# Expert stage and last feed-forward stage: deeper load ring, expert stores moved to the GpSimd queue, longer unrolls and wider pipeline lags

A Trainium2 kernel in raw Bass, reviewed for correctness before it was run.

## The reference

~~~python
import numpy as np
import jax
import jax.numpy as jnp
def _softmax(x, axis=-1):
    return jax.nn.softmax(x, axis=axis)
def _gelu(x):
    return jax.nn.gelu(x, approximate=True)
def _silu(x):
    return jax.nn.silu(x)
def _sigmoid(x):
    return jax.nn.sigmoid(x)
def _layernorm(x, axis=-1, eps=1e-05):
    m = jnp.mean(x, axis=axis, keepdims=True)
    v = jnp.var(x, axis=axis, keepdims=True)
    return (x - m) / jnp.sqrt(v + eps)
def _scatter_add(tgt, idx, src, axis=0):
    return tgt.at[idx].add(src)
def _segment_sum(src, seg, n):
    return jax.ops.segment_sum(src, seg, n)
kernel_name = 'mk_adj_ffn_d2_adj_r2_6aa6e4'
def setup_inputs(seed: int=0):
    np.random.seed(seed)
    _w = jnp.asarray
    def _rec_inputs():
        import jax
        import jax.numpy as jnp
        _gk = jax.random.key(seed)
        x = -0.0002928 + 1 * jax.random.normal(jax.random.fold_in(_gk, 1), (8, 1024, 128), jnp.float32)
        _a = jax.random.bernoulli(jax.random.fold_in(_gk, 2), 0.0078125, (8, 1024, 1024))
        _a = jnp.logical_or(_a, jnp.swapaxes(_a, -1, -2))
        _a = jnp.logical_or(_a, jnp.eye(1024, dtype=bool))
        _af = _a.astype(jnp.float32)
        _af = _af * jax.random.uniform(jax.random.fold_in(_gk, 3), (8, 1024, 1024), jnp.float32, 0.05, 1)
        adj = _af
        return (x, adj)
    x, adj = _rec_inputs()
    def _L0_gnn_setup():
        import jax, jax.numpy as jnp
        import numpy as np
        B, N, D, H = (8, 1024, 128, 512)
        RMS_EPS = 1e-06
        def _rmsnorm(h, w, eps=RMS_EPS):
            var = jnp.mean(jnp.square(h), axis=-1, keepdims=True)
            return h * jax.lax.rsqrt(var + eps) * w
        key = jax.random.key(seed)
        ks = jax.random.split(key, 5)
        x = jax.random.normal(ks[0], (B, N, D), dtype=jnp.float32)
        adjacency = jax.random.uniform(ks[1], (B, N, N), dtype=jnp.float32)
        epsilon = jnp.zeros((), dtype=jnp.float32)
        W1 = jax.random.normal(ks[2], (D, H), dtype=jnp.float32) * (1.0 / np.sqrt(D))
        b1 = jnp.zeros((H,), dtype=jnp.float32)
        rms_weight = jnp.ones((H,), dtype=jnp.float32)
        W2 = jax.random.normal(ks[3], (H, D), dtype=jnp.float32) * (1.0 / np.sqrt(H))
        b2 = jnp.zeros((D,), dtype=jnp.float32)
        return {'x': x, 'adjacency': adjacency, 'epsilon': epsilon, 'W1': W1, 'b1': b1, 'rms_weight': rms_weight, 'W2': W2, 'b2': b2}
    _L0_gnn_all = _L0_gnn_setup()
    _L0_gnn_in = {k: v for k, v in _L0_gnn_all.items() if k in ('epsilon', 'W1', 'b1', 'rms_weight', 'W2', 'b2')}
    del _L0_gnn_all
    def _L0_ffn_setup():
        import jax, jax.numpy as jnp
        import numpy as np
        E = 8
        K = 2
        D = 128
        H = 256
        DOUT = 128
        EPS = 1e-05
        key = jax.random.key(seed)
        ks = jax.random.split(key, 9)
        s = 0.02
        return {'x': jax.random.normal(ks[0], (4, 4096, D), jnp.float32), 'gamma': 1.0 + 0.05 * jax.random.normal(ks[1], (D,), jnp.float32), 'beta': 0.05 * jax.random.normal(ks[2], (D,), jnp.float32), 'Wr': 0.01 * jax.random.normal(ks[3], (D, E), jnp.float32), 'br': jnp.zeros((E,), jnp.float32), 'W1': s * jax.random.normal(ks[4], (E, D, H), jnp.float32), 'b1': s * jax.random.normal(ks[5], (E, H), jnp.float32), 'W2': s * jax.random.normal(ks[6], (E, H, DOUT), jnp.float32), 'b2': s * jax.random.normal(ks[7], (E, DOUT), jnp.float32)}
    _L0_ffn_all = _L0_ffn_setup()
    _L0_ffn_in = {k: v for k, v in _L0_ffn_all.items() if k in ('gamma', 'beta', 'Wr', 'br', 'W1', 'b1', 'W2', 'b2')}
    del _L0_ffn_all
    def _L1_gnn_setup():
        import jax, jax.numpy as jnp
        import numpy as np
        LN_EPS = 1e-05
        key = jax.random.key(seed)
        k1, k2, k3, k4 = jax.random.split(key, 4)
        B, N, F, O = (8, 1024, 128, 128)
        x = jax.random.normal(k1, (B, N, F), dtype=jnp.float32)
        adj = jax.random.uniform(k2, (B, N, N), dtype=jnp.float32)
        gamma = jnp.ones((F,), jnp.float32)
        beta = jnp.zeros((F,), jnp.float32)
        W_self = jax.random.normal(k3, (F, O), dtype=jnp.float32) * (1.0 / np.sqrt(F))
        W_neigh = jax.random.normal(k4, (F, O), dtype=jnp.float32) * (1.0 / np.sqrt(F))
        return {'x': x, 'adj': adj, 'gamma': gamma, 'beta': beta, 'W_self': W_self, 'W_neigh': W_neigh}
    _L1_gnn_all = _L1_gnn_setup()
    _L1_gnn_in = {k: v for k, v in _L1_gnn_all.items() if k in ('gamma', 'beta', 'W_self', 'W_neigh')}
    del _L1_gnn_all
    def _L1_ffn_setup():
        import jax, jax.numpy as jnp
        import numpy as np
        B, T, IN_DIM = (64, 128, 128)
        HID, OUT_DIM = (256, 128)
        N_LAYERS, N_EXPERTS, N_SHARED = (2, 16, 1)
        key = jax.random.key(seed)
        ks = jax.random.split(key, 10)
        s = 0.02
        x = jax.random.normal(ks[0], (B, T, IN_DIM), dtype=jnp.float32)
        route_id = jax.random.randint(ks[1], (B,), 0, N_EXPERTS)
        Wi = jax.random.normal(ks[2], (HID, IN_DIM), dtype=jnp.float32) * s
        bi = jnp.zeros((HID,), dtype=jnp.float32)
        Wr = jax.random.normal(ks[3], (N_LAYERS, N_EXPERTS, HID, HID), dtype=jnp.float32) * s
        br = jax.random.normal(ks[4], (N_LAYERS, N_EXPERTS, HID), dtype=jnp.float32) * s
        Ws = jax.random.normal(ks[5], (N_LAYERS, N_SHARED, HID, HID), dtype=jnp.float32) * s
        bs = jax.random.normal(ks[6], (N_LAYERS, N_SHARED, HID), dtype=jnp.float32) * s
        Wo = jax.random.normal(ks[7], (OUT_DIM, HID), dtype=jnp.float32) * s
        bo = jnp.zeros((OUT_DIM,), dtype=jnp.float32)
        return {'x': x, 'route_id': route_id, 'Wi': Wi, 'bi': bi, 'Wr': Wr, 'br': br, 'Ws': Ws, 'bs': bs, 'Wo': Wo, 'bo': bo}
    _L1_ffn_all = _L1_ffn_setup()
    _L1_ffn_in = {k: v for k, v in _L1_ffn_all.items() if k in ('route_id', 'Wi', 'bi', 'Wr', 'br', 'Ws', 'bs', 'Wo', 'bo')}
    del _L1_ffn_all
    return {'x': x, 'adj': adj, 'L0_gnn_epsilon': _L0_gnn_in['epsilon'], 'L0_gnn_W1': _L0_gnn_in['W1'], 'L0_gnn_b1': _L0_gnn_in['b1'], 'L0_gnn_rms_weight': _L0_gnn_in['rms_weight'], 'L0_gnn_W2': _L0_gnn_in['W2'], 'L0_gnn_b2': _L0_gnn_in['b2'], 'L0_ffn_gamma': _L0_ffn_in['gamma'], 'L0_ffn_beta': _L0_ffn_in['beta'], 'L0_ffn_Wr': _L0_ffn_in['Wr'], 'L0_ffn_br': _L0_ffn_in['br'], 'L0_ffn_W1': _L0_ffn_in['W1'], 'L0_ffn_b1': _L0_ffn_in['b1'], 'L0_ffn_W2': _L0_ffn_in['W2'], 'L0_ffn_b2': _L0_ffn_in['b2'], 'L1_gnn_gamma': _L1_gnn_in['gamma'], 'L1_gnn_beta': _L1_gnn_in['beta'], 'L1_gnn_W_self': _L1_gnn_in['W_self'], 'L1_gnn_W_neigh': _L1_gnn_in['W_neigh'], 'L1_ffn_route_id': _L1_ffn_in['route_id'], 'L1_ffn_Wi': _L1_ffn_in['Wi'], 'L1_ffn_bi': _L1_ffn_in['bi'], 'L1_ffn_Wr': _L1_ffn_in['Wr'], 'L1_ffn_br': _L1_ffn_in['br'], 'L1_ffn_Ws': _L1_ffn_in['Ws'], 'L1_ffn_bs': _L1_ffn_in['bs'], 'L1_ffn_Wo': _L1_ffn_in['Wo'], 'L1_ffn_bo': _L1_ffn_in['bo']}
def reference(x, adj, L0_gnn_epsilon, L0_gnn_W1, L0_gnn_b1, L0_gnn_rms_weight, L0_gnn_W2, L0_gnn_b2, L0_ffn_gamma, L0_ffn_beta, L0_ffn_Wr, L0_ffn_br, L0_ffn_W1, L0_ffn_b1, L0_ffn_W2, L0_ffn_b2, L1_gnn_gamma, L1_gnn_beta, L1_gnn_W_self, L1_gnn_W_neigh, L1_ffn_route_id, L1_ffn_Wi, L1_ffn_bi, L1_ffn_Wr, L1_ffn_br, L1_ffn_Ws, L1_ffn_bs, L1_ffn_Wo, L1_ffn_bo):
    import jax
    import jax.numpy as jnp
    def _L0_gnn_ref(x, adjacency, epsilon, W1, b1, rms_weight, W2, b2):
        import jax, jax.numpy as jnp
        import numpy as np
        B, N, D, H = (8, 1024, 128, 512)
        RMS_EPS = 1e-06
        def _rmsnorm(h, w, eps=RMS_EPS):
            var = jnp.mean(jnp.square(h), axis=-1, keepdims=True)
            return h * jax.lax.rsqrt(var + eps) * w
        neighbor_sum = jnp.einsum('bnm,bmd->bnd', adjacency, x)
        agg = epsilon * x + neighbor_sum
        h = jnp.einsum('bnd,dh->bnh', agg, W1) + b1
        h = jax.nn.silu(_rmsnorm(h, rms_weight))
        out = jnp.einsum('bnh,hd->bnd', h, W2) + b2
        return out
    def _L0_ffn_ref(x, gamma, beta, Wr, br, W1, b1, W2, b2):
        import jax, jax.numpy as jnp
        import numpy as np
        E = 8
        K = 2
        D = 128
        H = 256
        DOUT = 128
        EPS = 1e-05
        mu = jnp.mean(x, axis=-1, keepdims=True)
        var = jnp.mean(jnp.square(x - mu), axis=-1, keepdims=True)
        xn = (x - mu) * jax.lax.rsqrt(var + EPS) * gamma + beta
        logits = jnp.einsum('bsd,de->bse', xn, Wr) + br
        top_vals, top_idx = jax.lax.top_k(logits, K)
        w = jax.nn.softmax(top_vals, axis=-1)
        w_full = jnp.einsum('bsk,bske->bse', w, jax.nn.one_hot(top_idx, E, dtype=w.dtype))
        y = jnp.zeros(x.shape[:-1] + (DOUT,), x.dtype)
        for e in range(E):
            h = jax.nn.gelu(jnp.einsum('bsd,dh->bsh', xn, W1[e]) + b1[e], approximate=False)
            y_e = jnp.einsum('bsh,hd->bsd', h, W2[e]) + b2[e]
            y = y + y_e * w_full[..., e, None]
        return y
    def _L1_gnn_ref(x, adj, gamma, beta, W_self, W_neigh):
        import jax, jax.numpy as jnp
        import numpy as np
        LN_EPS = 1e-05
        mu = jnp.mean(x, axis=-1, keepdims=True)
        var = jnp.mean(jnp.square(x - mu), axis=-1, keepdims=True)
        xn = (x - mu) * jax.lax.rsqrt(var + LN_EPS) * gamma + beta
        d_out = jnp.sum(adj, axis=1)
        d_in = jnp.sum(adj, axis=2)
        s_out = jnp.where(d_out != 0, jax.lax.rsqrt(d_out), 0.0)
        s_in = jnp.where(d_in != 0, jax.lax.rsqrt(d_in), 0.0)
        A_norm = s_out[:, :, None] * adj * s_in[:, None, :]
        eye = jnp.eye(adj.shape[1], dtype=adj.dtype)
        L = eye[None, :, :] - A_norm
        neighbor = jnp.einsum('bij,bjf->bif', L, xn)
        pre = xn @ W_self + neighbor @ W_neigh
        return jax.nn.softplus(pre)
    def _L1_ffn_ref(x, route_id, Wi, bi, Wr, br, Ws, bs, Wo, bo):
        import jax, jax.numpy as jnp
        import numpy as np
        B, T, IN_DIM = (64, 128, 128)
        HID, OUT_DIM = (256, 128)
        N_LAYERS, N_EXPERTS, N_SHARED = (2, 16, 1)
        flat = x.reshape(-1, x.shape[-1])
        n_tok = flat.shape[0]
        route = jnp.repeat(route_id, n_tok // route_id.shape[0])
        h = jax.nn.relu(flat @ Wi.T + bi)
        n_layers, n_experts = (Wr.shape[0], Wr.shape[1])
        for l in range(n_layers):
            shared = (jnp.einsum('nd,shd->snh', h, Ws[l]) + bs[l][:, None, :]).mean(axis=0)
            routed = jnp.zeros_like(h)
            for e in range(n_experts):
                ye = h @ Wr[l, e].T + br[l, e]
                routed = routed + jnp.where((route == e)[:, None], ye, 0.0)
            h = jax.nn.relu(shared + routed + h)
        out = h @ Wo.T + bo
        return out.reshape(*x.shape[:-1], out.shape[-1])
    x = x + _L0_gnn_ref(_layernorm(x, axis=-1), adj, L0_gnn_epsilon, L0_gnn_W1, L0_gnn_b1, L0_gnn_rms_weight, L0_gnn_W2, L0_gnn_b2)
    x = x + _L0_ffn_ref(_layernorm(x, axis=-1), L0_ffn_gamma, L0_ffn_beta, L0_ffn_Wr, L0_ffn_br, L0_ffn_W1, L0_ffn_b1, L0_ffn_W2, L0_ffn_b2)
    x = x + _L1_gnn_ref(_layernorm(x, axis=-1), adj, L1_gnn_gamma, L1_gnn_beta, L1_gnn_W_self, L1_gnn_W_neigh)
    x = x + _L1_ffn_ref(_layernorm(x, axis=-1), L1_ffn_route_id, L1_ffn_Wi, L1_ffn_bi, L1_ffn_Wr, L1_ffn_br, L1_ffn_Ws, L1_ffn_bs, L1_ffn_Wo, L1_ffn_bo)
    return x
_drawn_inputs = setup_inputs
def setup_inputs(seed=0):
    import zlib
    import numpy as np
    out = dict(_drawn_inputs(seed))
    spreads = {'L0_gnn_b1': (0.0, 0.382),
     'L0_gnn_rms_weight': (1.0, 0.2),
     'L0_gnn_b2': (0.0, 0.1),
     'L0_ffn_br': (0.0, 0.343),
     'L1_gnn_gamma': (1.0, 0.2),
     'L1_gnn_beta': (0.0, 0.396),
     'L1_ffn_bi': (0.0, 0.623),
     'L1_ffn_bo': (0.0, 0.304)}
    factors = {'L0_ffn_gamma': 8.0,
     'L0_ffn_beta': 8.0,
     'L0_ffn_Wr': 4.419,
     'L0_ffn_W1': 2.977,
     'L0_ffn_b1': 8.0,
     'L0_ffn_W2': 2.909,
     'L0_ffn_b2': 6.242,
     'L1_ffn_Wr': 4.471,
     'L1_ffn_br': 8.0,
     'L1_ffn_Ws': 4.571,
     'L1_ffn_bs': 8.0}
    for name, (base, spread) in spreads.items():
        noise = np.random.default_rng([zlib.crc32(name.encode()), seed]).standard_normal(out[name].shape)
        drawn = base * np.exp(spread * noise) if base else spread * noise
        out[name] = jnp.asarray(drawn.astype(out[name].dtype))
    for name, factor in factors.items():
        out[name] = (out[name] * factor).astype(out[name].dtype)
    return out
~~~

## The kernel before

This version passed the check below.

Parts that the change does not touch are left out, as marked.

~~~python
from contextlib import ExitStack
import concourse.bass as bass
from concourse import mybir
ALU = mybir.AluOpType
ACT = mybir.ActivationFunctionType
F32 = mybir.dt.float32
F16 = mybir.dt.float16
BF16 = mybir.dt.bfloat16
I32 = mybir.dt.int32
U32 = mybir.dt.uint32
AX_X = mybir.AxisListType.X
P = 128
B, N, D = 8, 1024, 128
T = B * N // P
TB = N // P
H0 = 512
HC = H0 // P
E, HE = 8, 256
HB = HE // P
TS = 256
NT = (2 * B * N + E * (TS - 1)) // TS
CAP = B * N + TS
L1, E1 = 2, 16
LN_EPS = 1e-5
RMS_EPS = 1e-6
WSCALE = 16.0
UA = 2 * TB
LAG_A = 13
UD = 4
LAG_D = 5
class Tile:
    def __init__(self, base, j, unroll):
        self.n = base * unroll + j
        self.s = j % unroll
        self.g = base * (unroll // TB) + j // TB if unroll >= TB else None
        self.base, self.j = base, j
def lagged(eng, emit, total, unroll, lag):
    def at(step):
        return lambda k: Tile(0, step - k, unroll) if 0 <= step - k < total else None
    first, loops = -(-lag // unroll), total // unroll
    for step in range(first * unroll):
        emit(at(step))
    with eng.Fori(first, loops) as base:
        for j in range(unroll):
            emit(lambda k: Tile(base, j - k, unroll))
    for step in range(loops * unroll, total + lag):
        emit(at(step))
def at_least(eng, sem, n):
    if not isinstance(n, int) or n > 0:
        eng.wait_ge(sem, n)
def settled(eng, started):
    eng.wait_ge(started, 1)
def row(t, i):
    return t[:, i] if isinstance(i, int) else t[:, bass.ds(i, 1)].rearrange("p a b -> p (a b)")
def build(nc, inp, out, stages="ARBCD"):
    with ExitStack() as ctx:
        def sb(name, shape, dt=F32):
            return ctx.enter_context(nc.sbuf_tensor(name, shape, dt))
        def sem(name):
            return ctx.enter_context(nc.semaphore(name))
        ps = ctx.enter_context(nc.psum_tensor("ps", [P, 8, 512], F32))
        x = sb("x", [P, T, D])
        adjT = sb("adjT", [P, 2, TB, N])
        ident = sb("ident", [P, P])
        ident16 = sb("ident16", [P, P], F16)
        tri = sb("tri", [P, P], BF16)
        ones = sb("ones", [P, P], BF16)
# ... lines 68 to 80 left out
        gcol = sb("gcol", [P, 3])
        ew1 = sb("ew1", [P, E * 2, HE], F16)
        ew2 = sb("ew2", [P, E, HB * D])
        eb1 = sb("eb1", [P, E * HB])
        eb2 = sb("eb2", [P, E, D])
        rw_f = sb("rw_f", [P, 2, E])
        rw = sb("rw", [P, 2, E], F16)
        rb = sb("rb", [P, TB, E])
        lng = sb("lng", [P, 2, D])
# ... lines 90 to 103 left out
        rank = sb("rank", [P, T, E])
        etab = sb("etab", [1, NT], I32)
        btable = sb("btable", [1, NT], I32)
        back = sb("back", [P, T, 2], U32)
        WORK = 10800
        work = sb("work", [P, WORK])
        def carver():
            at = [0]
            def carve(shape, dt=F32):
# ... lines 113 to 121 left out
                names = " ".join("abcd"[:len(shape)])
                return a.rearrange(f"p ({names}) -> p {names}", **dict(zip("abcd", shape)))
            return carve
        xs_rows = nc.dram_tensor("expert_rows", [E * CAP + TS, 2 * D], F16, kind="Internal").ap()
        y_rows = nc.dram_tensor("expert_out", [NT * TS, D], F32, kind="Internal").ap()
# ... lines 127 to 207 left out
        r_hi = sem("r_hi")
        r_lo = sem("r_lo")
        r_tr = sem("r_tr")
        r_zt = sem("r_zt")
        r_lg = sem("r_lg")
        r_pick = sem("r_pick")
        r_cum = sem("r_cum")
        r_pos = sem("r_pos")
        r_slot = sem("r_slot")
        r_scat = sem("r_scat")
        r_vc = sem("r_vc")
        r_pc = sem("r_pc")
        r_cnt = sem("r_cnt")
        r_tab = sem("r_tab")
        r_pad = sem("r_pad")
        b_load = [sem(f"b_load{k}") for k in range(3)]
        b_tr = sem("b_tr")
        b_zt = sem("b_zt")
        b_h = sem("b_h")
        b_gelu = sem("b_gelu")
        b_y = sem("b_y")
        b_out = sem("b_out")
        b_store = [sem(f"b_store{k}") for k in range(3)]
        in_ap = inp
        wr = carver()
        z = wr([TB, D])
        zhl = wr([TB, 2 * D], F16)
        zT = wr([TB, 2, P], F16)
        bnR = wr([TB, 6])
        mvR = wr([TB, 2])
        scR = wr([TB])
# ... lines 239 to 255 left out
        pad = wr([2, E], U32)
        zrow = wr([2 * D], F16)
        iota_t = wr([NT])
        over = wr([NT, E])
        part = wr([NT, E])
        e_f = wr([NT])
        b_f = wr([NT])
        wr2 = carver()
        wh = wr2([T, E])
# ... lines 265 to 279 left out
        CONST = [
# ... lines 281 to 298 left out
        def stage_r_dve(dve):
            V = nc.vector
            dve.wait_ge(s_x, T)
            V.memset(zrow, 0.0).then_inc(r_zero, 1)
            CH = 5
            with dve.Fori(0, B) as g:
                base = g * CH
                xg = x[:, bass.ds(g * TB, TB), :]
                for i in range(TB):
                    bn = V.bn_stats(bnR[:, i], xg[:, i])
                bn.then_inc(r_vc, 1)
                dve.wait_ge(r_vc, base + 1)
                settled(dve, s_const)
                for i in range(TB):
# ... lines 313 to 322 left out
                V.scalar_tensor_tensor(logit, ps[:, 2, 0:TB * E].rearrange("p (t e) -> p t e", e=E), 1.0 / WSCALE,
                                       rb[:], ALU.mult, ALU.add).then_inc(r_vc, 1)
                dve.wait_ge(r_vc, base + 2)
                settled(dve, s_const)
                for i in range(TB):
                    mx = V.max(top[:, i], logit[:, i])
                mx.then_inc(r_vc, 1)
                dve.wait_ge(r_vc, base + 3)
                V.tensor_tensor(gap[:, bass.ds(g * TB, TB)], top[:, :, 1], top[:, :, 0], ALU.subtract)
                for i in range(TB):
                    mi = V.max_index(topi[:, i], top[:, i], logit[:, i])
                mi.then_inc(r_vc, 1)
                dve.wait_ge(r_vc, base + 4)
                V.tensor_copy(topf, topi[:, :, 0:2]).then_inc(r_vc, 1)
                dve.wait_ge(r_vc, base + 5)
                oh = onehot[:, bass.ds(g * TB, TB), :, :]
                for k in range(2):
# ... lines 340 to 380 left out
            V.tensor_reduce(e_f[0:1], over[0:1], AX_X, ALU.add)
            link(V.tensor_tensor(part[0:1], over[0:1], tiles_e[0:1].unsqueeze(1).to_broadcast([1, NT, E]), ALU.mult))
            link(V.tensor_reduce(b_f[0:1], part[0:1], AX_X, ALU.add))
            link(V.tensor_tensor(b_f[0:1], it, b_f[0:1], ALU.subtract))
            link(V.tensor_scalar(b_f[0:1], b_f[0:1], float(TS), None, ALU.mult))
            link(V.scalar_tensor_tensor(b_f[0:1], e_f[0:1], float(CAP), b_f[0:1], ALU.mult, ALU.add))
            V.tensor_scalar(btable[:], b_f[0:1], float(E * CAP), None, ALU.min)
            link(V.tensor_scalar(etab[:], e_f[0:1], float(E - 1), None, ALU.min))
            V.engine_nop().then_inc(r_tab, 1)
            link(V.tensor_scalar(first_r, first_t[:, 0:E], float(TS), None, ALU.mult))
            dve.wait_ge(r_scat, B * 2 * TB * 16)
            link(V.tensor_tensor(wh, rank[:], first_r.unsqueeze(1).to_broadcast([P, T, E]), ALU.add))
# ... lines 393 to 397 left out
        def stage_r_pool(pool):
            G = nc.gpsimd
            pool.wait_ge(s_x, T)
            G.memset(cum[:, 0], 0.0).then_inc(r_pc, 1)
            CH = TB + 3
            with pool.Fori(0, B) as g:
                base = g * CH + 1
                pool.wait_ge(r_stats, g + 1)
                settled(pool, s_const)
                G.tensor_scalar(mvR[:, :, 1], mvR[:, :, 1], 1.0 + LN_EPS, LN_EPS * LN_EPS, ALU.mult, ALU.add).then_inc(r_pc, 1)
                pool.wait_ge(r_pc, base + 1)
                G.tensor_tensor(scR, mvR[:, :, 1], mhalf[:, 0:TB], ALU.pow).then_inc(r_sc, 1)
                pool.wait_ge(r_pick, g + 1)
                for t in range(TB):
                    G.tensor_tensor(cum[:, t + 1], cum[:, t], pick[:, t], ALU.add).then_inc(r_pc, 1)
                    pool.wait_ge(r_pc, base + 2 + t)
                    settled(pool, s_const)
                G.tensor_copy(cum16, cum[:, 0:TB]).then_inc(r_pc, 1)
                pool.wait_ge(r_pc, base + TB + 2)
                settled(pool, s_const)
                G.tensor_copy(cum[:, 0], cum[:, TB]).then_inc(r_pc, 1)
                pool.wait_ge(r_pc, base + TB + 3)
                settled(pool, s_const)
                G.engine_nop().then_inc(r_cum, 1)
                pool.wait_ge(r_slot, g + 1)
                settled(pool, s_const)
                for t in range(TB):
                    for k in range(2):
                        G.indirect_dma_start(xs_rows, bass.IndirectOffsetOnAxis(slot[:, k, t:t + 1], 0),
                                             zhl[:, t, :], None).then_inc(r_scat, 16)
            pool.wait_ge(r_pos, B)
            settled(pool, s_const)
            G.tensor_copy(cum16[:, 0], cum[:, 0]).then_inc(r_cum, 1)
            pool.wait_ge(r_zero, 1)
            for s in range(TS // P):
                G.dma_start(xs_rows[E * CAP + s * P:E * CAP + (s + 1) * P, :], zrow).then_inc(r_padded, 16)
            pool.wait_ge(r_pad, 1)
            for s in range(TS // P):
                for e in range(E):
                    G.indirect_dma_start(xs_rows, bass.IndirectOffsetOnAxis(pad[:, s, e:e + 1], 0), zrow, None).then_inc(r_padded, 16)
        SCATTERED = 16 * B * 2 * TB
        PADDED = 16 * TS // P * (E + 1)
        def stage_r_act(act):
            S = nc.scalar
            act.wait_ge(s_x, T)
            with act.Fori(0, B) as g:
# ... lines 444 to 446 left out
                act.wait_ge(r_tr, g + 1)
                S.copy(zT.rearrange("p t s q -> p (t s q)"), ps[:, 0:2].rearrange("p a b -> p (a b)").bitcast(F16)).then_inc(r_zt, 1)
        def stage_r_pe(pe):
            M = nc.tensor
            pe.wait_ge(s_x, T)
            tr = ps[:, 0:2].rearrange("p a b -> p (a b)").bitcast(F16).rearrange("p (t s q) -> p t s q", t=TB, s=2)
            with pe.Fori(0, B) as g:
                pe.wait_ge(r_lo, g + 1)
# ... lines 455 to 457 left out
                mm.then_inc(r_tr, 1)
                pe.wait_ge(r_zt, g + 1)
                for t in range(TB):
                    for n, (a, b) in enumerate(((0, 0), (1, 0), (0, 1))):
                        mm = M.matmul(ps[:, 2, t * E:(t + 1) * E], zT[:, t, a], rw[:, b], start=(n == 0), stop=(n == 2))
                mm.then_inc(r_lg, 1)
                pe.wait_ge(r_pick, g + 1)
                pos = ps[:, 3, 0:TB * E]
                M.matmul(pos, tri[:], pick16.rearrange("p t e -> p (t e)"), start=True, stop=False)
                pe.wait_ge(r_cum, g + 1)
                M.matmul(pos, ones[:], cum16.rearrange("p t e -> p (t e)"), start=False, stop=True).then_inc(r_pos, 1)
            pe.wait_ge(r_cum, B + 1)
            pe.wait_ge(r_slot, B)
            M.matmul(ps[:, 3, 0:E], ones[:], cum16[:, 0], start=True, stop=True).then_inc(r_cnt, 1)
        wb = carver()
        zin = wb([3, TS // P, 2 * D], F16)
        zTb = wb([2, 2, TS], F16)
        hT = wb([2, HB, TS])
        yo = wb([3, TS // P, D])
        UB = 6
        def stage_b_sp(sp):
            sp.wait_ge(r_tab, 1)
            sp.wait_ge(r_scat, SCATTERED)
            sp.wait_ge(r_padded, PADDED)
            sp.wait_ge(r_back, 1)
            def load(t, s):
                b = s % 3
                at_least(sp, b_tr, t - 2)
                row0 = sp.value_load(btable[0:1, bass.ds(t, 1)], min_val=0, max_val=E * CAP)
                sp.dma_start(zin[:, b], xs_rows[bass.ds(row0, TS), :].rearrange("(s p) c -> p s c", p=P)).then_inc(b_load[b], 16)
            def store(t, s):
                b = s % 3
                sp.wait_ge(b_out, t + 1)
                sp.dma_start(y_rows[bass.ds(t * TS, TS), :].rearrange("(s p) c -> p s c", p=P), yo[:, b]).then_inc(b_store[b], 16)
            def emit(tile):
                if t := tile(0):
                    load(t.n, t.s)
                if t := tile(3):
                    store(t.n, t.s)
            lagged(sp, emit, NT, UB, 3)
        def stage_b_pe(pe):
            M = nc.tensor
            pe.wait_ge(r_tab, 1)
            pe.wait_ge(s_const2, 16 * len(CONST2))
            def emit(tile):
                if t := tile(0):
                    b = t.s % 3
                    pe.wait_ge(b_load[b], loads_of(t))
                    at_least(pe, b_zt, t.n - 1)
                    tr = ps[:, t.s % 2].bitcast(F16)[:, 0:2 * TS].rearrange("p (h q) -> p h q", h=2)
                    for s in range(TS // P):
                        for h in range(2):
                            mm = M.transpose(tr[:, h, s * P:(s + 1) * P], zin[:, b, s, h * D:(h + 1) * D], ident16[:])
                    mm.then_inc(b_tr, 1)
                if t := tile(1):
                    e = pe.value_load(etab[0:1, bass.ds(t.n, 1)], min_val=0, max_val=E - 1)
                    pe.wait_ge(b_zt, t.n + 1)
                    at_least(pe, b_gelu, t.n - 1)
                    for c in range(HB):
                        for n, (a, w) in enumerate(((0, 0), (0, 1), (1, 0))):
                            mm = M.matmul(ps[:, 2 + t.s % 2, c * TS:(c + 1) * TS],
                                          ew1[:, bass.ds(e * 2 + w, 1), c * P:(c + 1) * P].rearrange("p a b -> p (a b)"),
                                          zTb[:, t.s % 2, a], start=(n == 0), stop=(n == 2))
                    mm.then_inc(b_h, 1)
                if t := tile(2):
                    e = pe.value_load(etab[0:1, bass.ds(t.n, 1)], min_val=0, max_val=E - 1)
                    pe.wait_ge(b_gelu, t.n + 1)
                    at_least(pe, b_out, t.n - 1)
                    for s in range(TS // P):
                        for c in range(HB):
                            mm = M.matmul(ps[:, 4 + t.s % 2, s * D:(s + 1) * D], hT[:, t.s % 2, c, s * P:(s + 1) * P],
                                          ew2[:, bass.ds(e, 1), c * D:(c + 1) * D].rearrange("p a b -> p (a b)"),
                                          start=(c == 0), stop=(c == HB - 1))
                    mm.then_inc(b_y, 1)
            lagged(pe, emit, NT, UB, 2)
        def stage_b_act(act):
            S = nc.scalar
            act.wait_ge(r_tab, 1)
            act.wait_ge(r_back, 1)
            def emit(tile):
                if t := tile(1):
                    e = act.value_load(etab[0:1, bass.ds(t.n, 1)], min_val=0, max_val=E - 1)
                    act.wait_ge(b_h, t.n + 1)
                    at_least(act, b_y, t.n - 1)
                    for c in range(HB):
                        ge = S.activation(hT[:, t.s % 2, c], ps[:, 2 + t.s % 2, c * TS:(c + 1) * TS], ACT.Gelu,
                                          bias=eb1[:, bass.ds(e * HB + c, 1)], scale=1.0 / WSCALE)
                    ge.then_inc(b_gelu, 1)
            lagged(act, emit, NT, UB, 1)
        def stage_b_dve(dve):
            V = nc.vector
            def emit(tile):
                if t := tile(0):
                    dve.wait_ge(b_tr, t.n + 1)
                    at_least(dve, b_h, t.n - 1)
                    V.tensor_copy(zTb[:, t.s % 2].rearrange("p h q -> p (h q)"), ps[:, t.s % 2].bitcast(F16)[:, 0:2 * TS]).then_inc(b_zt, 1)
                if t := tile(2):
                    e = dve.value_load(etab[0:1, bass.ds(t.n, 1)], min_val=0, max_val=E - 1)
                    dve.wait_ge(b_y, t.n + 1)
                    if not (isinstance(t.n, int) and t.n < 3):
                        dve.wait_ge(b_store[t.s % 3], loads_of(t) - 16)
                    V.tensor_tensor(yo[:, t.s % 3], ps[:, 4 + t.s % 2, 0:2 * D].rearrange("p (s d) -> p s d", d=D),
                                    eb2[:, bass.ds(e, 1), :].to_broadcast([P, TS // P, D]), ALU.add).then_inc(b_out, 1)
            lagged(dve, emit, NT, UB, 2)
        def loads_of(t):
            return 16 * (t.n // 3 + 1) if isinstance(t.n, int) else t.base * (16 * UB // 3) + 16 * (t.j // 3 + 1)
        wc = carver()
        yg = wc([2, TB, 2, D])
        xnC = wc([2, TB, D])
        xsC = wc([2, TB, D])
        qC = wc([2, D])
        qxT = wc([2, 2 * D])
        soft = wc([TB, D])
        junkC = wc([N], BF16)
        bnC = wc([TB, 6])
        mvC = wc([TB, 2])
        rsC = wc([TB])
        dout = wc([2, TB])
        zero_d = wc([TB])
        nso = wc([2, TB])
        gexp = wc([T])
        places = wc([2, TB, 2], U32)
        gden = wc([T])
        FRONT, MAIN = TB, 2 * TB
        LAG_C = MAIN + 15
        def graph_loads(t):
            return (t.g - (t.s // TB)) // 2 + 1 if isinstance(t.n, int) else t.base + t.j // UA + 1
        def stage_c_sp(sp):
            sp.wait_ge(s_agg, T)
# ... lines 587 to 590 left out
        def stage_c_sp_loop(sp):
            with sp.Fori(1, B // 2) as bb:
                for p in range(2):
                    sp.wait_ge(c_agg, (bb * 2 + p - 1) * TB)
                    sp.wait_ge(c_dout, (bb * 2 + p - 1) * TB)
                    sp.dma_start(adjT[:, p], in_ap["adjT"][bass.ds(bb * 2 + p, 1)].rearrange("g p m n -> (g p) m n")).then_inc(c_adj[p], 16)
        def b_is_over(eng):
            eng.wait_ge(b_out, NT)
            for k in range(3):
                eng.wait_ge(b_store[k], 16 * len(range(k, NT, 3)))
        def stage_c_pool(pool):
            G = nc.gpsimd
# ... lines 603 to 614 left out
            def emit(tile):
                if t := tile(0):
                    par, i = t.s // TB, t.s % TB
                    if i == 0:
                        at_least(pool, c_comb, t.g - 1)
                        settled(pool, s_const)
                        G.tensor_copy(places[:, par], back[:, bass.ds(t.n, TB), :]).then_inc(c_places, 1)
                        pool.wait_ge(c_places, t.g + 1)
                        settled(pool, s_const)
                    for k in range(2):
                        G.indirect_dma_start(yg[:, par, i, k, :], None, y_rows,
                                             bass.IndirectOffsetOnAxis(places[:, par, i, k:k + 1], 0)).then_inc(c_gath[par], 16)
                if (t := tile(FRONT)) and t.s % TB == 3:
# ... lines 628 to 632 left out
                if (t := tile(MAIN)) and t.s % TB == 0:
# ... lines 634 to 644 left out
                    G.tensor_tensor(nso[:, par], nso[:, par], zero_d, ALU.mult).then_inc(c_nso, 1)
            lagged(pool, emit, T, UA, LAG_C)
        def stage_c_dve(dve):
            V = nc.vector
# ... lines 649 to 664 left out
            def emit(tile):
                if t := tile(FRONT):
                    par, i = t.s // TB, t.s % TB
                    tiles = [t.n - i + k for k in range(TB)]
                    if i < 2:
# ... lines 670 to 673 left out
                        for k in range(TB):
                            ins = V.scalar_tensor_tensor(row(x, tiles[k]), yg[:, par, k, i], gw[:, i, bass.ds(tiles[k], 1)],
                                                         row(x, tiles[k]), ALU.mult, ALU.add)
                        ins.then_inc(c_v0 if i == 0 else c_comb, 1)
                    elif i == 2:
                        dve.wait_ge(c_comb, t.g + 1)
# ... lines 680 to 715 left out
                if (t := tile(MAIN + 14)) and t.s % TB == 0:
                    b0 = 4 + 2 * (t.s // TB)
                    dve.wait_ge(c_ln, t.g + 1)
                    V.scalar_tensor_tensor(soft.rearrange("p t d -> p (t d)"), ps[:, b0:b0 + 2].rearrange("p a b -> p (a b)"), 0.0,
                                           soft.rearrange("p t d -> p (t d)"), ALU.max, ALU.add).then_inc(c_sp, 1)
                if (t := tile(MAIN + 15)) and t.s % TB == 0:
                    dve.wait_ge(c_sp, t.g + 1)
# ... lines 723 to 725 left out
        def stage_c_act(act):
            S = nc.scalar
            b_is_over(act)
            S.activation(gexp, gap[:], ACT.Exp).then_inc(c_gexp, 1)
            def emit(tile):
# ... lines 731 to 750 left out
                if (t := tile(MAIN + 13)) and t.s % TB == 0:
                    act.wait_ge(c_exp, t.g + 1)
                    S.activation(sf, sf, ACT.Ln, bias=1.0).then_inc(c_ln, 1)
            lagged(act, emit, T, UA, LAG_C)
        def stage_c_pe(pe):
            M = nc.tensor
            b_is_over(pe)
            def emit(tile):
# ... lines 759 to 772 left out
                if t := tile(MAIN + 2):
# ... lines 774 to 779 left out
                    M.matmul(o, qxT[:, t.s % 2, D:2 * D], wsn[:, 1], start=False, stop=True).then_inc(c_pre, 1)
            lagged(pe, emit, T, UA, LAG_C)
        wd = carver()
        zD = wd([2, D])
# ... lines 784 to 794 left out
        def stage_d_out(sp):
            with sp.Fori(0, T // UD) as b:
                sp.wait_ge(d_x, (b + 1) * UD)
                sp.dma_start(out[:, bass.ds(b * UD, UD), :], x[:, bass.ds(b * UD, UD), :]).then_inc(s_out, 16)
            sp.wait_ge(s_out, 16 * (T // UD))
        def stage_d_dve(dve):
            V = nc.vector
            dve.wait_ge(c_x, B)
            wrv = [adjT[:, l].rearrange("p a b -> p (a b)").rearrange("p (e c h) -> p e c h", e=E1, c=HB) for l in range(L1)]
            def emit(tile):
                if t := tile(0):
                    V.bn_stats(bnD[:, t.s % 2], row(x, t.n)).then_inc(d_bn, 1)
                    dve.wait_ge(d_bn, t.n + 1)
                    settled(dve, s_const)
                    V.bn_aggr(mvD[:, t.s % 4], bnD[:, t.s % 2]).then_inc(d_stats, 1)
                if t := tile(1):
                    dve.wait_ge(d_rs, t.n + 1)
                    at_least(dve, d_tr, t.n - 1)
                    V.tensor_scalar(zD[:, t.s % 2], row(x, t.n), mvD[:, t.s % 4, 0:1], rsD[:, t.s % 4:t.s % 4 + 1],
                                    ALU.subtract, ALU.mult).then_inc(d_z, 1)
                for l in range(L1):
                    if t := tile(2 + l):
                        e = dve.value_load(route[0:1, bass.ds(t.n, 1)], min_val=0, max_val=E1 - 1)
                        if isinstance(t.n, int):
                            dve.wait_ge(d_wr[l], 16)
                        at_least(dve, d_h[l + 1], t.n - 1)
                        V.tensor_tensor(weff[l][:, t.s % 2], wrv[l][:, bass.ds(e, 1)].rearrange("p a c h -> p (a c) h"),
                                        ws[:, l * HB:(l + 1) * HB], ALU.add).then_inc(d_weff[l], 1)
                if t := tile(5):
                    dve.wait_ge(d_o, t.n + 1)
                    V.tensor_tensor(row(x, t.n), row(x, t.n), ps[:, 6 + t.s % 2, 0:D], ALU.add).then_inc(d_x, 1)
            lagged(dve, emit, T, UD, LAG_D)
        def stage_d_pool(pool):
            G = nc.gpsimd
            pool.wait_ge(c_x, B)
            def emit(tile):
                if t := tile(0):
                    pool.wait_ge(d_stats, t.n + 1)
                    at_least(pool, d_z, t.n - 3)
                    settled(pool, s_const)
                    G.tensor_scalar(mvD[:, t.s % 4, 1:2], mvD[:, t.s % 4, 1:2], LN_EPS, None, ALU.add).then_inc(d_pv, 1)
                    pool.wait_ge(d_pv, t.n + 1)
                    G.tensor_tensor(rsD[:, t.s % 4:t.s % 4 + 1], mvD[:, t.s % 4, 1:2], mhalf[:, 0:1], ALU.pow).then_inc(d_rs, 1)
            lagged(pool, emit, T, UD, LAG_D)
        def stage_d_act(act):
            S = nc.scalar
            act.wait_ge(c_x, B)
            def emit(tile):
                if t := tile(1):
                    act.wait_ge(d_tr, t.n + 1)
                    at_least(act, d_h[0], t.n - 1)
                    S.copy(zTD[:, t.s % 2], ps[:, 0, 0:P]).then_inc(d_zt, 1)
                for l in range(L1 + 1):
                    if t := tile(2 + l):
                        if l:
                            e = act.value_load(route[0:1, bass.ds(t.n, 1)], min_val=0, max_val=E1 - 1)
                        act.wait_ge(d_h[l], t.n + 1)
                        at_least(act, d_h[l + 1] if l < L1 else d_o, t.n - 1)
                        for c in range(HB):
                            src = (ps[:, 1, c * P:(c + 1) * P] if l == 0 else
                                   ps[:, 2 * l + t.s % 2, c * P:(c + 1) * P])
                            bias = bi[:, c:c + 1] if l == 0 else btab[:, (l - 1) * HB + c, bass.ds(e, 1)]
                            ins = S.activation(hD[l][:, t.s % 2, c * P:(c + 1) * P], src, ACT.Relu, bias=bias)
                        ins.then_inc(d_r[l], 1)
            lagged(act, emit, T, UD, LAG_D)
        def stage_d_pe(pe):
            M = nc.tensor
            pe.wait_ge(c_x, B)
            def emit(tile):
                if t := tile(1):
                    pe.wait_ge(d_z, t.n + 1)
                    at_least(pe, d_zt, t.n)
                    M.transpose(ps[:, 0, 0:P], zD[:, t.s % 2], ident[:]).then_inc(d_tr, 1)
                if t := tile(2):
                    pe.wait_ge(d_zt, t.n + 1)
                    at_least(pe, d_r[0], t.n)
                    for c in range(HB):
                        mm = M.matmul(ps[:, 1, c * P:(c + 1) * P], wi[:, c * P:(c + 1) * P],
                                      zTD[:, t.s % 2], start=True, stop=True)
                    mm.then_inc(d_h[0], 1)
                for l in range(L1):
                    if t := tile(3 + l):
                        pe.wait_ge(d_weff[l], t.n + 1)
                        pe.wait_ge(d_r[l], t.n + 1)
                        at_least(pe, d_r[l + 1], t.n - 1)
                        for c in range(HB):
                            for k in range(HB):
                                mm = M.matmul(ps[:, 2 + 2 * l + t.s % 2, c * P:(c + 1) * P], weff[l][:, t.s % 2, k, c * P:(c + 1) * P],
                                              hD[l][:, t.s % 2, k * P:(k + 1) * P], start=(k == 0), stop=(k == HB - 1))
                        mm.then_inc(d_h[l + 1], 1)
                if t := tile(5):
                    pe.wait_ge(d_r[L1], t.n + 1)
                    at_least(pe, d_x, t.n - 1)
                    o = ps[:, 6 + t.s % 2, 0:D]
                    for k in range(HB):
                        M.matmul(o, hD[L1][:, t.s % 2, k * P:(k + 1) * P], wo[:, k], start=(k == 0), stop=False)
                    M.matmul(o, ones[0:3, :], rows[:, H0 + D:H0 + 2 * D], start=False, stop=True).then_inc(d_o, 1)
            lagged(pe, emit, T, UD, LAG_D)
        @block.sync
        def _(sp):
            for dst, name in CONST:
                sp.dma_start(dst, in_ap[name]).then_inc(s_const, 16)
            half = 2 * TB
            sp.dma_start(x[:, 0:half, :], in_ap["x"][:, 0:half, :]).then_inc(s_x0, 16)
            sp.dma_start(x[:, half:T, :], in_ap["x"][:, half:T, :]).then_inc(s_x1, 16)
            def load(g, p, first):
                if not first:
                    sp.wait_ge(s_agg, (g - 1) * TB)
                sp.dma_start(adjT[:, p], in_ap["adjT"][bass.ds(g, 1)].rearrange("g p m n -> (g p) m n")).then_inc(s_adj[p], 16)
            load(0, 0, True)
            load(1, 1, True)
            with sp.Fori(1, B // 2) as bb:
                load(bb * 2, 0, False)
                load(bb * 2 + 1, 1, False)
            for dst, name in CONST2:
                sp.dma_start(dst, in_ap[name]).then_inc(s_const2, 16)
            if "R" in stages:
                stage_r_sp(sp)
            if "C" in stages:
                stage_c_sp(sp)
            if "B" in stages:
                stage_b_sp(sp)
            if "C" in stages:
                stage_c_sp_loop(sp)
            if stages[-1] == "C":
                sp.wait_ge(c_x, B)
                sp.dma_start(out, x[:]).then_inc(s_out, 16)
                sp.wait_ge(s_out, 16)
            if "D" in stages:
                stage_d_sp(sp)
                stage_d_out(sp)
            if stages[-1] in "ARB":
                sp.wait_ge(s_x, T)
                sp.dma_start(out, x[:]).then_inc(s_out, 16)
                sp.wait_ge(s_out, 16)
        @block.vector
        def _(dve):
# ... lines 932 to 936 left out
            V = nc.vector
# ... lines 938 to 967 left out
            def emit(tile):
# ... lines 969 to 978 left out
                if t := tile(0):
                    dve.wait_ge(s_x1 if not isinstance(t.n, int) else s_x0, 16)
                    V.bn_stats(bnA, row(x, t.n)).then_inc(s_vc, 1)
                    dve.wait_ge(s_vc, t.n + 1)
                    settled(dve, s_const)
                    V.bn_aggr(mvA[:, t.s % 4, :], bnA).then_inc(s_stats, 1)
                if t := tile(9):
                    dve.wait_ge(s_agg, t.n + 1)
                    at_least(dve, s_aggt, t.n - 1)
                    V.scalar_tensor_tensor(agg_sb[:, t.s % 2], xn[:, t.s, 0:D], epsx[:, 0:1], ps[:, t.s % 2, 0:D],
                                           ALU.mult, ALU.add)
                    V.tensor_copy(din[:, bass.ds(t.n, 1)], ps[:, t.s % 2, D:D + 1]).then_inc(s_aggv, 1)
                if t := tile(13):
                    dve.wait_ge(s_y, t.n + 1)
                    V.tensor_tensor(row(x, t.n), row(x, t.n), ps[:, 6 + t.s % 2, 0:D], ALU.add).then_inc(s_x, 1)
            lagged(dve, emit, T, UA, LAG_A)
            if "R" in stages:
                stage_r_dve(dve)
            if "B" in stages:
                stage_b_dve(dve)
            if "C" in stages:
                stage_c_dve(dve)
            if "D" in stages:
                stage_d_dve(dve)
        @block.gpsimd
        def _(pool):
            G = nc.gpsimd
# ... lines 1006 to 1008 left out
            def emit(tile):
# ... lines 1010 to 1016 left out
                if t := tile(0):
# ... lines 1018 to 1021 left out
                    pool.wait_ge(s_pc, pool_count(t, 0))
                    G.tensor_tensor(rsA[:, t.s % 4, 0:1], mvA[:, t.s % 4, 1:2], mhalf[:, 0:1], ALU.pow).then_inc(s_rstd, 1)
            def pool_count(t, lag):
                if lag == 11:
                    n = t.n + 11
                    if isinstance(t.n, int):
                        return t.n + 1 + min(n, T)
                    return t.n + 1 + n
                n = t.n
                if isinstance(n, int):
                    return n + 1 + max(0, n - 11 + 1)
                return n + 1 + n - 10
            lagged(pool, emit, T, UA, LAG_A)
            if "R" in stages:
                stage_r_pool(pool)
            if "C" in stages:
                stage_c_pool(pool)
            if "D" in stages:
                stage_d_pool(pool)
        @block.scalar
        def _(act):
            S = nc.scalar
            def emit(tile):
                if t := tile(11):
                    act.wait_ge(s_u, t.n + 1)
                    at_least(act, s_st, t.n - 1)
                    S.activation(su[:, t.s % 2], u[:, t.s % 2], ACT.Silu).then_inc(s_silu, 1)
                if t := tile(10):
                    act.wait_ge(s_aggt, t.n + 1)
                    at_least(act, s_h, t.n - 1)
                    S.copy(aggT[:, t.s % 2], ps[:, 2, 0:D]).then_inc(s_aggc, 1)
# ... lines 1053 to 1055 left out
                if t := tile(11):
                    act.wait_ge(s_st, t.n + 1)
                    at_least(act, s_y, t.n - 1)
                    S.copy(sT[:, t.s % 2], ps[:, 5]).then_inc(s_stc, 1)
            lagged(act, emit, T, UA, LAG_A)
            if "R" in stages:
                stage_r_act(act)
            if "B" in stages:
                stage_b_act(act)
            if "C" in stages:
                stage_c_act(act)
            if "D" in stages:
                stage_d_act(act)
        @block.tensor
        def _(pe):
            M = nc.tensor
# ... lines 1072 to 1077 left out
            def emit(tile):
# ... lines 1079 to 1103 left out
                if t := tile(12):
# ... lines 1105 to 1109 left out
                    M.matmul(ps[:, 6 + t.s % 2, 0:D], ones[0:3, :], rows[:, H0:H0 + D], start=False, stop=True).then_inc(s_y, 1)
            lagged(pe, emit, T, UA, LAG_A)
            if "R" in stages:
                stage_r_pe(pe)
            if "B" in stages:
                stage_b_pe(pe)
            if "C" in stages:
                stage_c_pe(pe)
            if "D" in stages:
                stage_d_pe(pe)
_OUTS = [((B, N, D), "float32")]
def kernel(**inputs):
# ... lines 1122 to 1127 left out
    arrays = {
# ... lines 1129 to 1132 left out
        "c_iota": rep(np.tile(np.arange(E, dtype=np.float32), TB)),
        "c_ecap": rep(np.tile(np.arange(E, dtype=np.float32) * CAP, TB)),
# ... lines 1135 to 1143 left out
    arrays |= {
# ... lines 1145 to 1148 left out
        "rb": rep(np.tile(f("L0_ffn_br"), TB)),
# ... lines 1150 to 1164 left out
    for name, a in arrays.items():
        a = np.ascontiguousarray(a)
        data[f"in_{name}"] = a
        aps[name] = nc.dram_tensor(f"in_{name}", a.shape, _mybir.dt.from_np(a.dtype), kind="ExternalInput").ap()
    out = nc.dram_tensor("out_0", (P, T, D), F32, kind="ExternalOutput").ap()
# ... lines 1170 to 1174 left out
~~~

## The change

The expert stage gets six input slots instead of three, so that loads run further ahead. Its output stores move from the sync queue to the GpSimd queue, so a store that waits for its data no longer holds back the next load. Both the expert loop and the last feed-forward loop are unrolled further (12 and 16 tiles) to pay for fewer loop back-edges. In the last stage the hand-overs of `zD` from DVE to PE and of the output from PE to DVE each get a full step of slack, raising the lag from 5 to 7.

~~~diff
--- before.py
+++ after.py
@@ -25,10 +25,10 @@
 RMS_EPS = 1e-6
 WSCALE = 16.0
 UA = 2 * TB
 LAG_A = 13
-UD = 4
-LAG_D = 5
+UD = 16
+LAG_D = 7
 class Tile:
     def __init__(self, base, j, unroll):
         self.n = base * unroll + j
         self.s = j % unroll
@@ -36,9 +36,9 @@
         self.base, self.j = base, j
 def lagged(eng, emit, total, unroll, lag):
     def at(step):
         return lambda k: Tile(0, step - k, unroll) if 0 <= step - k < total else None
-    first, loops = -(-lag // unroll), total // unroll
+    first, loops = max(1, -(-lag // unroll)), total // unroll
     for step in range(first * unroll):
         emit(at(step))
     with eng.Fori(first, loops) as base:
         for j in range(unroll):
@@ -219,9 +219,9 @@
         r_pc = sem("r_pc")
         r_cnt = sem("r_cnt")
         r_tab = sem("r_tab")
         r_pad = sem("r_pad")
-        b_load = [sem(f"b_load{k}") for k in range(3)]
+        b_load = [sem(f"b_load{k}") for k in range(6)]
         b_tr = sem("b_tr")
         b_zt = sem("b_zt")
         b_h = sem("b_h")
         b_gelu = sem("b_gelu")
@@ -469,41 +469,40 @@
             pe.wait_ge(r_cum, B + 1)
             pe.wait_ge(r_slot, B)
             M.matmul(ps[:, 3, 0:E], ones[:], cum16[:, 0], start=True, stop=True).then_inc(r_cnt, 1)
         wb = carver()
-        zin = wb([3, TS // P, 2 * D], F16)
+        zin = wb([6, TS // P, 2 * D], F16)
         zTb = wb([2, 2, TS], F16)
         hT = wb([2, HB, TS])
         yo = wb([3, TS // P, D])
-        UB = 6
+        UB = 12
         def stage_b_sp(sp):
             sp.wait_ge(r_tab, 1)
             sp.wait_ge(r_scat, SCATTERED)
             sp.wait_ge(r_padded, PADDED)
             sp.wait_ge(r_back, 1)
-            def load(t, s):
-                b = s % 3
-                at_least(sp, b_tr, t - 2)
-                row0 = sp.value_load(btable[0:1, bass.ds(t, 1)], min_val=0, max_val=E * CAP)
-                sp.dma_start(zin[:, b], xs_rows[bass.ds(row0, TS), :].rearrange("(s p) c -> p s c", p=P)).then_inc(b_load[b], 16)
-            def store(t, s):
-                b = s % 3
-                sp.wait_ge(b_out, t + 1)
-                sp.dma_start(y_rows[bass.ds(t * TS, TS), :].rearrange("(s p) c -> p s c", p=P), yo[:, b]).then_inc(b_store[b], 16)
             def emit(tile):
                 if t := tile(0):
-                    load(t.n, t.s)
-                if t := tile(3):
-                    store(t.n, t.s)
-            lagged(sp, emit, NT, UB, 3)
+                    b = t.s % 6
+                    at_least(sp, b_tr, t.n - 5)
+                    row0 = sp.value_load(btable[0:1, bass.ds(t.n, 1)], min_val=0, max_val=E * CAP)
+                    sp.dma_start(zin[:, b], xs_rows[bass.ds(row0, TS), :].rearrange("(s p) c -> p s c", p=P)).then_inc(b_load[b], 16)
+            lagged(sp, emit, NT, UB, 0)
+        def stage_b_pool(pool):
+            def emit(tile):
+                if t := tile(0):
+                    b = t.s % 3
+                    pool.wait_ge(b_out, t.n + 1)
+                    nc.gpsimd.dma_start(y_rows[bass.ds(t.n * TS, TS), :].rearrange("(s p) c -> p s c", p=P), yo[:, b]).then_inc(b_store[b], 16)
+            lagged(pool, emit, NT, UB, 0)
         def stage_b_pe(pe):
             M = nc.tensor
             pe.wait_ge(r_tab, 1)
             pe.wait_ge(s_const2, 16 * len(CONST2))
             def emit(tile):
                 if t := tile(0):
-                    b = t.s % 3
-                    pe.wait_ge(b_load[b], loads_of(t))
+                    b = t.s % 6
+                    pe.wait_ge(b_load[b], uses_of(t, 6))
                     at_least(pe, b_zt, t.n - 1)
                     tr = ps[:, t.s % 2].bitcast(F16)[:, 0:2 * TS].rearrange("p (h q) -> p h q", h=2)
                     for s in range(TS // P):
                         for h in range(2):
@@ -554,14 +553,14 @@
                 if t := tile(2):
                     e = dve.value_load(etab[0:1, bass.ds(t.n, 1)], min_val=0, max_val=E - 1)
                     dve.wait_ge(b_y, t.n + 1)
                     if not (isinstance(t.n, int) and t.n < 3):
-                        dve.wait_ge(b_store[t.s % 3], loads_of(t) - 16)
+                        dve.wait_ge(b_store[t.s % 3], uses_of(t, 3) - 16)
                     V.tensor_tensor(yo[:, t.s % 3], ps[:, 4 + t.s % 2, 0:2 * D].rearrange("p (s d) -> p s d", d=D),
                                     eb2[:, bass.ds(e, 1), :].to_broadcast([P, TS // P, D]), ALU.add).then_inc(b_out, 1)
             lagged(dve, emit, NT, UB, 2)
-        def loads_of(t):
-            return 16 * (t.n // 3 + 1) if isinstance(t.n, int) else t.base * (16 * UB // 3) + 16 * (t.j // 3 + 1)
+        def uses_of(t, ring):
+            return 16 * (t.n // ring + 1) if isinstance(t.n, int) else t.base * (16 * UB // ring) + 16 * (t.j // ring + 1)
         wc = carver()
         yg = wc([2, TB, 2, D])
         xnC = wc([2, TB, D])
         xsC = wc([2, TB, D])
@@ -812,16 +811,16 @@
                     at_least(dve, d_tr, t.n - 1)
                     V.tensor_scalar(zD[:, t.s % 2], row(x, t.n), mvD[:, t.s % 4, 0:1], rsD[:, t.s % 4:t.s % 4 + 1],
                                     ALU.subtract, ALU.mult).then_inc(d_z, 1)
                 for l in range(L1):
-                    if t := tile(2 + l):
+                    if t := tile(3 + l):
                         e = dve.value_load(route[0:1, bass.ds(t.n, 1)], min_val=0, max_val=E1 - 1)
                         if isinstance(t.n, int):
                             dve.wait_ge(d_wr[l], 16)
                         at_least(dve, d_h[l + 1], t.n - 1)
                         V.tensor_tensor(weff[l][:, t.s % 2], wrv[l][:, bass.ds(e, 1)].rearrange("p a c h -> p (a c) h"),
                                         ws[:, l * HB:(l + 1) * HB], ALU.add).then_inc(d_weff[l], 1)
-                if t := tile(5):
+                if t := tile(7):
                     dve.wait_ge(d_o, t.n + 1)
                     V.tensor_tensor(row(x, t.n), row(x, t.n), ps[:, 6 + t.s % 2, 0:D], ALU.add).then_inc(d_x, 1)
             lagged(dve, emit, T, UD, LAG_D)
         def stage_d_pool(pool):
@@ -839,14 +838,14 @@
         def stage_d_act(act):
             S = nc.scalar
             act.wait_ge(c_x, B)
             def emit(tile):
-                if t := tile(1):
+                if t := tile(2):
                     act.wait_ge(d_tr, t.n + 1)
                     at_least(act, d_h[0], t.n - 1)
                     S.copy(zTD[:, t.s % 2], ps[:, 0, 0:P]).then_inc(d_zt, 1)
                 for l in range(L1 + 1):
-                    if t := tile(2 + l):
+                    if t := tile(3 + l):
                         if l:
                             e = act.value_load(route[0:1, bass.ds(t.n, 1)], min_val=0, max_val=E1 - 1)
                         act.wait_ge(d_h[l], t.n + 1)
                         at_least(act, d_h[l + 1] if l < L1 else d_o, t.n - 1)
@@ -860,30 +859,30 @@
         def stage_d_pe(pe):
             M = nc.tensor
             pe.wait_ge(c_x, B)
             def emit(tile):
-                if t := tile(1):
+                if t := tile(2):
                     pe.wait_ge(d_z, t.n + 1)
                     at_least(pe, d_zt, t.n)
                     M.transpose(ps[:, 0, 0:P], zD[:, t.s % 2], ident[:]).then_inc(d_tr, 1)
-                if t := tile(2):
+                if t := tile(3):
                     pe.wait_ge(d_zt, t.n + 1)
                     at_least(pe, d_r[0], t.n)
                     for c in range(HB):
                         mm = M.matmul(ps[:, 1, c * P:(c + 1) * P], wi[:, c * P:(c + 1) * P],
                                       zTD[:, t.s % 2], start=True, stop=True)
                     mm.then_inc(d_h[0], 1)
                 for l in range(L1):
-                    if t := tile(3 + l):
+                    if t := tile(4 + l):
                         pe.wait_ge(d_weff[l], t.n + 1)
                         pe.wait_ge(d_r[l], t.n + 1)
                         at_least(pe, d_r[l + 1], t.n - 1)
                         for c in range(HB):
                             for k in range(HB):
                                 mm = M.matmul(ps[:, 2 + 2 * l + t.s % 2, c * P:(c + 1) * P], weff[l][:, t.s % 2, k, c * P:(c + 1) * P],
                                               hD[l][:, t.s % 2, k * P:(k + 1) * P], start=(k == 0), stop=(k == HB - 1))
                         mm.then_inc(d_h[l + 1], 1)
-                if t := tile(5):
+                if t := tile(6):
                     pe.wait_ge(d_r[L1], t.n + 1)
                     at_least(pe, d_x, t.n - 1)
                     o = ps[:, 6 + t.s % 2, 0:D]
                     for k in range(HB):
@@ -1033,8 +1032,10 @@
                 return n + 1 + n - 10
             lagged(pool, emit, T, UA, LAG_A)
             if "R" in stages:
                 stage_r_pool(pool)
+            if "B" in stages:
+                stage_b_pool(pool)
             if "C" in stages:
                 stage_c_pool(pool)
             if "D" in stages:
                 stage_d_pool(pool)
~~~

## The check

The check is the build for the chip, then a run in the instruction-level simulator with its race detector on. The run must end, and the outputs must be finite and agree with the reference within bounds. The ways it can end:

A. it passes
B. a data race: two accesses to the same memory (SBUF, PSUM or DRAM) that nothing orders, a PSUM bank conflict among them
C. a semaphore race: a wait that different increments can meet, or an increment or clear that is not ordered with a wait and can change what the wait sees
D. deadlock or hang: instructions wait on each other for ever, whether the build finds the cycle, the simulator stops, or the run times out
E. NaN or inf turns up in an output or on the way
F. wrong values: finite, but they differ from the reference by more than the check allows
G. a read of memory that was never written or still holds another tile's data, or an access out of bounds
H. the build refuses the kernel: no space, an operand or instruction that the hardware rules do not allow, or a check of the builder such as low-precision accumulation
I. the chip stops the program with an error

## The review, before the run

**Loop driver.** `NT` is 18424 // 256 = 71. With `UB = 12` there are 5 blocks: steps 0–11 peeled, base 1–4 covering 12–59, and a tail from 60. With lag 0, `max(1, ...)` peels one block, so `at_least` sees integers for the early tiles. With `UD = 16` and lag 7, steps 0–15 are peeled, the loop covers 16–63 and the tail covers 64–70. At step 16 the deepest tile is 9, so no looped tile is negative. Ring sizes 2, 3, 4 and 6 divide the unrolls that use them.

**Input ring.** Load t overwrites tile t−6. `at_least(sp, b_tr, t.n - 5)` requires exactly that tile to be transposed. PE waits `uses_of(t, 6)`, which is `32*base + 16*(j//6+1)`, equal to 16·(n//6+1). PE has passed its wait for load t−6 before load t starts. So one DMA is in flight per `b_load` semaphore, as the Trainium skill's "DMA: Bandwidth & Descriptors" page asks.

**Output ring.** DVE fills `yo[t%3]` after `b_store >= uses_of(t, 3) - 16`. For base 2, j = −2 this gives 128 + 0 − 16 = 112. That matches n = 22, where 22//3 = 7 earlier stores have used the slot. Pool stores after `pool.wait_ge(b_out, t.n + 1)`. There is no cycle, because store t−3 needs only DVE's tile t−3. `b_is_over` still expects 24, 24 and 23 stores.

**Pool program order.** `stage_b_pool` stands between stages R and C. All of R's scatters are already issued, and nothing visible in stage B waits for Pool's stage C work.

**Work overlay (one of the two places of least trust).** Previously zin, zTb, hT and yo filled words 0–3071, exactly the span of z, zhl and zT. Now zin takes 0–1535, zTb 1536–2047, hT 2048–3071 and yo 3072–3839. So yo newly covers bnR, mvR, scR and further small stage R tiles. The `slot`, `pad` and `zrow` tiles, read by DMA, may be among them.

The first yo write follows `b_y`, which traces back through PE, `b_load` and SP. SP first waited `r_tab`, `r_scat`, `r_padded` and `r_back`. `PADDED` = 288 = 18 DMAs × 16. PE's `cum16` and `pick16` reads, and Pool's last copy, precede `r_cnt`. That chain closes every visible reader. In stage C, yg covers 0–4095, so the larger footprint meets no new stage C tile.

**Last stage, progress.** At step i, DVE needs PE work only from step i−1. It also needs Pool's `d_rs` for tile i−1. PE needs DVE and ACT work from step i−1 or earlier. For example, `d_weff[0]` for tile i−4 is made at DVE step i−1, and `d_x` for tile i−8 likewise. ACT needs PE from step i at most. The order DVE, PE, ACT therefore always advances.

**Last stage, reuse.**
- zD is guarded by `d_tr >= t-1`, and zTD by `d_h[0] >= t-1`.
- weff and hD are guarded by the next matmul's count.
- Bank 0 is guarded by `d_zt >= t`, and bank 1 by `d_r[0] >= t`.
- Banks 2–5 are guarded by `d_r[l+1] >= t-1`, and banks 6–7 by `d_x >= t-1`.

These are absolute counts, so moving the lags does not weaken them. The mvD and rsD rings of four keep `d_z >= t-3`. `stage_d_out` now sends 4 chunks of 16 tiles, and both its waits scale with `UD`.

**Build.** `loads_of` is renamed, and both visible uses follow. `wb` ends at 3840 of 10800 words. Three semaphores are added. The other place of least trust is register demand: the DVE and ACT bodies of the last stage hold 32 `value_load` calls each, against 8 before. Each value is consumed within its own tile. A Pool store with a loop-dependent DRAM offset is also new, but SP used the same form.

**Numerics and initialisation.** No arithmetic changed. Each zin slot and each yo slot is fully written before it is read.

Chances: A 83%, B 5%, C 2%, D 2%, E 0.5%, F 1.5%, G 1%, H 4.5%, I 0.5%.

Forecast: A

## The result

The version passed the check.

## Which parts matter

Each of these was run through the same check:

- the change without its part at lines 29 to 223 (from `UD = 4`) of the kernel before: was refused by the build ("IndexError: list index out of range /   line 915, in _: stage_b_sp(sp) /   line 489, in stage_b_sp: lagged(sp, emit, NT, UB, 0)")
- the change without its part at lines 504 to 563 (from `b = t.s % 3`) of the kernel before: deadlocked ("DeadlockException: Deadlock detected! / simulate(): machine quiescent with 5 timeline(s) still parked — deadlock: /   core 0 I-12199: parked on SemWait { wait: SyncWait { sync_type: semaphore, id: 204, ant_name: Some("b_load0"), wait_mode: sem_ge_imm, wait_value: Some(48), wait_reg: None }, receive_overhead_ns: 12 }")

## Why

**Six load slots, and three places that must agree.** SP fills `zin[:, b]` with `b = t.s % 6` and increments `b_load[b]`. PE reads the same slot after `pe.wait_ge(b_load[b], uses_of(t, 6))`. The semaphore list must therefore also have six entries. Two runs show that this agreement is necessary.

- Without the part that contains `for k in range(6)`, the list has three entries. `b` reaches 3 while the SP loop is traced, and the build stops with "IndexError: list index out of range" at `lagged(sp, emit, NT, UB, 0)`.
- Without the part at lines 504 to 563, PE keeps `b = t.s % 3` and `loads_of`, while SP counts in rings of six. The run deadlocks.

**That deadlock, counted out.** In code order SP's load comes first. It waits `at_least(sp, b_tr, t.n - 5)` and then issues the DMA. PE's wait on `b_load` follows, and after it come the transposes that increment `b_tr`.

- With the old count, PE's tile 6 waits for `b_load[0]` at 16·(6//3+1) = 48. This is the printed "b_load0" with value 48, and tile 6 is the only tile of that slot with this value.
- SP raises `b_load[0]` at tiles 0, 6 and 12, so the value 48 needs tile 12.
- Tile 12 waits for `b_tr` at 7, but PE has transposed only tiles 0 to 5, so `b_tr` is 6.
- PE waits for SP's load, and SP waits for PE's transpose.

With `uses_of(t, 6)` PE's tile 6 asks for 32. SP's tile 6 supplies it, and that load needs only `b_tr` at 1.

**Reuse of a load slot.** Load t overwrites tile t−6. `b_tr >= t-5` means that tiles 0 to t−6 are transposed. A threshold one lower would let the DMA overwrite a slot that is still being read (not run).

**Output ring on the Pool queue.** DVE writes `yo[:, t.s % 3]` after `uses_of(t, 3) - 16` on `b_store`, so store t−3 has landed. The Pool store follows `pool.wait_ge(b_out, t.n + 1)`. At most one store per semaphore is in flight. `b_is_over` still finds 24, 24 and 23 stores, whichever queue issues them.

**Zero lag.** `max(1, ...)` peels one block even for lag 0, so `at_least` drops the non-positive thresholds of tiles 0 to 5. Without it the first SP loop trip would wait for negative values of `b_tr`. No run isolates this: the first run left it out too, but stopped on the short list.

**Last stage.** The lags moved in DVE, ACT and PE together, and `LAG_D` matches the deepest use, `tile(7)`. With `LAG_D = 5` the last step would be 68, so `tile(7)` would end at tile 61. `d_x` would stop at 62 and `stage_d_out` would wait for 64 for ever (not run). The reuse waits are absolute counts, so they still protect the slots and banks at the new spacing.

**Overlay of `work`.** `yo` now covers words 3072 to 3839, which stage R used before. SP's waits on `r_tab`, `r_scat`, `r_padded` and `r_back` precede the first load, and the first `yo` write depends on that load. The full version passed with the race detector on, which agrees with this.

**Not settled.** No run isolates the Pool move, the overlay, the peel, or the longer unroll and new lags of the last stage. For those, the explanation rests on the code and on the pass of the whole.

## On a chip

Nothing shown was run on a chip, so the pass leaves timing there open, including whether deeper loads and Pool-issued stores save any time. The Trainium skill's "SBUF — State Buffer" page says that Pool-issued DMA descriptors can be starved while VectorE runs a 2-port mode; both of stage B's VectorE instructions read PSUM, which by the skill's "VectorE: DVE Perf Modes" page excludes those modes.

## The review in hindsight

The forecast was right. The deciding step was matching producer and consumer of the load ring with numbers: "Load t overwrites tile t−6. `at_least(sp, b_tr, t.n - 5)` requires exactly that tile to be transposed", together with `uses_of` written out as 16·(n//6+1). Both left-out runs fail exactly where that agreement is broken, once at the length of the `b_load` list and once at PE's count.

The review also checked the symbolic form at a negative j (base 2, j = −2, giving 112). That is where a floor division could have gone wrong.

Its two places of least trust, the `work` overlay and register demand, did not fail. The overlay argument traced the waits back to stage R's visible last uses instead of relying on distance in time. The register question was named with a count of 32 `value_load` calls and the remark that each value is consumed within its own tile; the passing build answered it, not the review.

## What to carry to other kernels

When a ring is deepened, check at least four things together, besides the producer's reuse threshold and that the ring divides the unroll: the buffer's slots, the length of the semaphore list, the slot index on both sides, and the divisor in the wait count. One run shows a list left short stopping the build, and another shows a consumer left on the old ring deadlocking. Count the first few tiles of producer and consumer with real numbers: here the mismatch lets PE's waits pass for tiles 0 to 5 and locks at tile 6.
